# A change to a kernel

A Trainium2 kernel in raw Bass. Each change is traced through the code before it is run; then its result is given, and at the end why.

## The inputs

From the reference program:

~~~python
kernel_name = 'mk_xattn_ffn_d4_seqx_r8_2c4082'
~~~

The reference program's inputs, by name, type and shape:

~~~text
x: float32 [16, 128, 128]
ctx_768: float32 [16, 77, 96]
mask_BxS2_bf1: bool [16, 77]
L0_xattn_Wq: float32 [128, 1024]
L0_xattn_Wkv: float32 [96, 2048]
L0_xattn_Wproj: float32 [1024, 128]
L0_xattn_bproj: float32 [128]
L0_ffn_w_router: float32 [128, 8]
L0_ffn_b_router: float32 [8]
L0_ffn_w1: float32 [8, 128, 512]
L0_ffn_b1: float32 [8, 512]
L0_ffn_w2: float32 [8, 512, 128]
L0_ffn_b2: float32 [8, 128]
L1_xattn_Wq: float32 [128, 1024]
L1_xattn_Wk: float32 [96, 1024]
L1_xattn_Wv: float32 [96, 1024]
L1_xattn_Wo: float32 [1024, 128]
L1_xattn_bo: float32 [128]
L1_ffn_w_gate: int32 [384, 128]
L1_ffn_w_up: int32 [384, 128]
L1_ffn_w_down: int32 [128, 384]
L2_xattn_Wq: float32 [128, 128]
L2_xattn_bq: float32 [128]
L2_xattn_Wkv: float32 [256, 96]
L2_xattn_bkv: float32 [256]
L2_xattn_Wo: float32 [128, 128]
L2_xattn_bo: float32 [128]
L2_ffn_shared_w1: float32 [512, 128]
L2_ffn_shared_w2: float32 [128, 512]
L2_ffn_experts_w1: float32 [8, 512, 128]
L2_ffn_experts_w2: float32 [8, 128, 512]
L2_ffn_gate_w: float32 [8, 128]
L3_xattn_Wq: float32 [128, 128]
L3_xattn_Wk: float32 [96, 128]
L3_xattn_Wv: float32 [96, 128]
L3_xattn_Wo: float32 [128, 128]
L3_ffn_Wg_DN: float32 [128, 8]
L3_ffn_Wl1_ND2H: float32 [8, 128, 512]
L3_ffn_Wl2_NHD: float32 [8, 256, 128]
~~~

## The kernel

This version passes the check below. Parts that the changes do not touch are left out, as marked.

~~~python
import concourse.bass as bass
from concourse import mybir
from contextlib import ExitStack
F32 = mybir.dt.float32
I32 = mybir.dt.int32
U32 = mybir.dt.uint32
U8 = mybir.dt.uint8
ACT = mybir.ActivationFunctionType
ALU = mybir.AluOpType
AX = mybir.AxisListType
ds = bass.ds
P = 128
NB = 16
D = 128
NK = 77
C = 96
H = 16
UH = 4
NU = H // UH
UNITS = NB * NU
UW = UH * NK
KW = H * NK
# ... lines 23 to 33 left out
TILES3 = (NT + (E - 1) * (P - 1)) // P
TILES3 += TILES3 % 2
F0 = 512
F1 = 384
F2 = 512
# ... lines 39 to 59 stand in the diff
def spread(ap, dim, n):
    shape = list(ap.shape)
    assert shape[dim] == 1
    shape[dim] = n
    return ap.broadcast_to(shape)
class Attention:
    def __init__(self, n, wide, scale, bias, mask, wide_n=None, nar_n=None):
# ... lines 67 to 69 left out
        self.x_out = None
# ... lines 71 to 77 left out
class MlpRun:
    def __init__(self, tiles, width, gated, w1, w2, R):
        self.tiles, self.width, self.gated = tiles, width, gated
        self.w1, self.w2, self.R = w1, w2, R
        self.at = self.gates0 = self.rows0 = self.stored0 = 0
# ... lines 83 to 86 left out
class Chain:
    def __init__(self, eng, sem):
        self.eng, self.sem, self.base, self.n = eng, sem, 0, 0
    def link(self, ins):
        ins.then_inc(self.sem, 1)
        self.n += 1
        self.eng.wait_ge(self.sem, self.base + self.n)
    def enter(self, it, steps):
        self.before, self.steps = self.base + self.n, steps
        self.resume(it)
    def resume(self, it):
        self.base, self.n = self.before + it * self.steps, 0
    def leave(self, count):
        assert self.n == self.steps, (self.n, self.steps)
        self.base, self.n = self.before + count * self.steps, 0
class Turns:
    def __init__(self, eng, filled, emptied, banks):
        self.eng, self.filled, self.emptied, self.banks, self.n = eng, filled, emptied, banks, 0
    def bank(self):
        return self.banks[self.n % len(self.banks)]
    def claim(self):
        if self.n >= len(self.banks):
            self.eng.wait_ge(self.emptied, self.n - len(self.banks) + 1)
        return self.bank()
    def fill(self, ins):
        ins.then_inc(self.filled, 1)
        self.n += 1
    def take(self):
        self.eng.wait_ge(self.filled, self.n + 1)
        return self.bank()
# ... lines 117 to 121 left out
def build(nc, A, out, last_layer=8):
    ctx = ExitStack()
    with ctx:
        def sb(name, shape, dt=F32):
            return ctx.enter_context(nc.sbuf_tensor(name, shape, dt))
        def sem(name):
            return ctx.enter_context(nc.semaphore(name))
        psum = ctx.enter_context(nc.psum_tensor("psum", [P, 8 * 512], F32))
        bank = [psum[:, i * 512:(i + 1) * 512] for i in range(8)]
        S_BANK, PT_BANK = bank[0:2], bank[2:4]
        O_BANK, V_BANK, TR_BANK, Y_BANK = bank[4], bank[5], bank[6], bank[7]
        ident = sb("ident", [P, P])
        earlier = sb("earlier", [P, P])
# ... lines 135 to 141 stand in the diff
        steps128 = sb("steps128", [P, E, NB])
        trash = sb("trash", [P, 2, NB])
        X = sb("X", [P, NT])
        XN = sb("XN", [P, NT])
        CT = sb("CT", [C + 1, KW])
        R1 = sb("R1", [P, NB * KW])
        RP = sb("RP", [P, 3840])
        RV = sb("RV", [P, 2 * H * OB])
        RM = sb("RM", [P, H * D])
        RA = sb("RA", [P, 3296])
        RH = sb("RH", [P, 3072])
        RW = sb("RW", [P, 2304])
        wv = sb("wv", [C, H * 64])
# ... lines 155 to 158 left out
        nwo = [sb(f"nwo{i}", [P, D]) for i in range(2)]
# ... lines 160 to 164 left out
        mask8 = sb("mask8", [P, KW], U8)
# ... lines 166 to 187 left out
        rc = {n: sb(f"rc_{n}", [P, NB]) for n in
              "best1 best2 first1 first2 place1 place2 keep1 keep2 gate1 gate2 sum inv diff".split()}
        to_row = [sb(f"to_row{k}", [P, NB], U32) for k in range(2)]
        from_row = [sb(f"from_row{k}", [P, NB], U32) for k in range(2)]
        ec = {n: sb(f"ec_{n}", [P, E]) for n in "count tiles end end2 start".split()}
# ... lines 193 to 197 left out
        T_all = R1
# ... lines 199 to 203 left out
        kbd = [RP[:, i * QW:(i + 1) * QW] for i in range(KBD_RING)]
        vw = [RV[0:NK, i * H * OB:(i + 1) * H * OB].rearrange("k (h e) -> k h e", h=H) for i in range(2)]
        v_keys = [R[0:NK, 0:NB * D].rearrange("k (h b e) -> k h b e", h=H, b=NB) for R in (RH, RV)]
        MT = RM[0:C, :].rearrange("c (h d) -> c h d", h=H)
        kT_all = RM[:, 0:KW]
        ctx_nat = R1[0:NK, 0:NB * C].rearrange("k (b c) -> k b c", b=NB)
        def ra(at, n):
            return RA[:, at:at + n]
        Z = [ra(i * UW, UW) for i in range(2)]
        PR = [ra(2 * UW + i * UW, UW) for i in range(2)]
        PT = [RA[0:NK, 4 * UW + i * 512:4 * UW + (i + 1) * 512].rearrange("k (h q) -> k h q", h=UH) for i in range(2)]
        ON = [ra(4 * UW + 1024 + i * 256, 256) for i in range(2)]
        OT = [ra(4 * UW + 1536 + i * 256, 256).rearrange("p (j q) -> p j q", j=2) for i in range(2)]
        ZN = [ra(i * KW, KW) for i in range(2)]
# ... lines 218 to 225 stand in the diff
        hT0 = [RH[:, i * 1280:(i + 1) * 1280].rearrange("p (f t) -> p f t", f=4) for i in range(2)]
        o0 = [RA[:, i * 384:(i + 1) * 384].rearrange("p (r d) -> p r d", r=3) for i in range(2)]
        b2_rows = RA[:, 768:768 + E * D]
        w1n = RW[:, 0:1152]
        wg1, wu1 = RW[:, 1152:1152 + F1], RW[:, 1152 + F1:1152 + 2 * F1]
        wd1 = RW[:, 1920:2304].rearrange("p (j d) -> p j d", j=3)
        notmask = RW[:, 0:KW]
        hid = [RH[:, i * 512:(i + 1) * 512] for i in range(2)]
        gate = [RH[:, 1024 + i * 384:1024 + (i + 1) * 384] for i in range(2)]
        hidT = [RH[:, 1792 + i * 512:1792 + (i + 1) * 512].rearrange("p (j t) -> p j t", j=4) for i in range(2)]
# ... lines 236 to 238 left out
        shT = [R[:, 0:2048].rearrange("p (f t) -> p f t", f=4) for R in (RP, RH)]
        sh_gate = [RH[:, 2048 + i * 512:2048 + (i + 1) * 512] for i in range(2)]
        w1_2 = R1[:, 0:9 * 512]
        w2_2 = R1[:, 9 * 512:18 * 512]
        nat2 = [R1[:, (18 + i) * 512:(19 + i) * 512] for i in range(4)]
        w1_3 = R1[:, 22 * 512:30 * 512]
        w2_3 = R1[:, 30 * 512:34 * 512]
        rows_d = [nc.dram_tensor(f"rows{i}", [n + (2 * NT if i == 0 else 0), D], F32, kind="Internal")
                  for i, n in enumerate((CAP_ROWS, TILES2 * P, TILES3 * P))]
        outs_d = [nc.dram_tensor(f"outs{i}", [n, D], F32, kind="Internal")
                  for i, n in enumerate((CAP_ROWS, TILES2 * P, TILES3 * P))]
# ... lines 250 to 256 left out
        for n in ("x ctx wqk0 wvo0 wqk1 wvo1 narrow2 narrow3 rowsof misc b2 mlp1 mlp3").split():
# ... lines 258 to 264 left out
        notmask_ready = sem("notmask_ready")
        v_rowed = sem("v_rowed")
        n_kbd, n_vbd = sem("n_kbd"), sem("n_vbd")
        n_xn, n_xT_psum, n_xT = sem("n_xn"), sem("n_xT_psum"), sem("n_xT")
# ... lines 269 to 275 stand in the diff
        o_psum, on_ready = sem("o_psum"), sem("on_ready")
        oT_psum, oT_ready, y_psum = sem("oT_psum"), sem("oT_ready"), sem("y_psum")
        x_done = [sem(f"x_done{i}") for i in range(4)]
        stats_ready = sem("stats_ready")
# ... lines 280 to 291 left out
        sh_psum, sh_gated, sh_ready, so_psum, shared_done = (sem(n) for n in
                                                             "sh_psum sh_gated sh_ready so_psum shared_done".split())
# ... lines 294 to 304 left out
        for L in ATT:
# ... lines 306 to 315 left out
        for R in RT:
# ... lines 317 to 331 left out
        RO3.at = TILES2
# ... lines 333 to 355 left out
        def _(sp):
# ... lines 357 to 429 left out
            if last_layer >= 5:
                sp.wait_ge(emptied, STAGE_END["kv2"])
                for h, k0, k1, c, p0 in PIECES:
                    sp.dma_start(v_rows[p0:p0 + k1 - k0, c, :, :], v_keys[0][k0:k1, h, :, :]).then_inc(v_rowed, 16)
# ... lines 434 to 448 left out
            def load_rows(r):
                R = r.R
                sp.wait_ge(scattered, R.scatter0 + 16 * NB * R.k)
                def one(it, s):
                    if r.at or not isinstance(it, int):
                        sp.wait_ge(mT_psum, r.at + 4 * it + s - 3)
# ... lines 455 to 473 left out
        def _(pool):
            g = nc.gpsimd
            c = Chain(pool, const_step)
            c.link(g.memset(ident[:, :], 0.0))
            g.affine_select(out=ident[:, :], in_=ident[:, :], compare_op=ALU.not_equal, fill=1.0,
                            base=0, pattern=[[-1, P]], channel_multiplier=1).then_inc(ident_ready, 1)
# ... lines 480 to 482 left out
            c.link(g.affine_select(out=earlier[:, :], in_=earlier[:, :], compare_op=ALU.is_ge, fill=1.0,
                                   base=0, pattern=[[-1, P]], channel_multiplier=1))
            c.link(g.memset(headmask[:, :], 1.0))
            c.link(g.affine_select(out=headmask[:, :], in_=headmask[:, :], compare_op=ALU.is_ge, fill=0.0,
                                   base=0, pattern=[[-8, H]], channel_multiplier=1))
            c.link(g.affine_select(out=headmask[:, :], in_=headmask[:, :], compare_op=ALU.is_ge, fill=0.0,
                                   base=7, pattern=[[8, H]], channel_multiplier=-1))
            c.link(g.tensor_copy(slotmask[:, :], headmask[:, 0:4]))
# ... lines 491 to 505 stand in the diff
            c.link(g.iota(tcmp[:, :].bitcast(I32).rearrange("p (t e) -> p t e", e=E), pattern=[[1, TILES2], [0, E]], base=0, channel_multiplier=0))
            c.link(g.tensor_copy(tileno[:, :, :], tcmp[:, :].bitcast(I32).rearrange("p (t e) -> p t e", e=E)))
            c.link(g.iota(ecmp[:, :].bitcast(I32).rearrange("p (e j) -> p e j", e=E), pattern=[[0, E], [P, NB]], base=0, channel_multiplier=0))
            c.link(g.tensor_copy(steps128[:, :, :], ecmp[:, :].bitcast(I32).rearrange("p (e j) -> p e j", e=E)))
            picks = scratch_i[:, 0:2 * NB].rearrange("p (k t) -> p k t", k=2)
            c.link(g.iota(picks, pattern=[[NT, 2], [P, NB]], base=CAP_ROWS, channel_multiplier=1))
# ... lines 512 to 514 left out
            for i, n in enumerate((CAP_ROWS, TILES2 * P, TILES3 * P)):
                view = rows_d[i][0:n, :].rearrange("(t p) d -> p t d", p=P)
                z = spread(zero_tile[:, :].rearrange("p (o d) -> p o d", o=1), 1, n // P)
                pool.dma_start(view, z).then_inc(zeroed, 16)
            def pool_attention(L, R=None):
                def one(it, s, first):
                    b = 2 * it + s
                    if not first:
                        pool.wait_ge(v_psum, L.v0 + 2 * (b - 2) + 2)
                    g.tensor_copy(cts[s][:, :], CT[0:C, ds(b * NK, NK)]).then_inc(cts_ready, 1)
                def pair(it):
                    for s in range(2):
                        one(it, s, False)
                        add_bias(L, 2 * it + s - 2, xn_ready, L.batch0)
                        if R is not None and it + 2 < NB // 2:
                            gather(R, it + 2, s)
                pool.wait_ge(emptied, STAGE_END["ct"])
                if R is not None:
                    gather(R, 0)
                    gather(R, 1)
                one(0, 0, True)
                one(0, 1, True)
                if R is not None:
                    gather(R, 2)
# ... lines 539 to 545 left out
            def add_bias(L, b, normed, base):
                pool.wait_ge(normed, base + b + 1)
                g.tensor_tensor(X[:, ds(b * D, D)], X[:, ds(b * D, D)], bo_rows[L.bias][:, :], ALU.add).then_inc(bias_added, 1)
            def pool_narrow(L, R=None):
                B = L.n0
                def keys(b):
                    if b >= KBD_RING:
                        pool.wait_ge(n_s, 2 * (B + b - KBD_RING + 1))
                    g.tensor_tensor(kbd[b % KBD_RING].rearrange("p (h k) -> p h k", k=NK),
                                    spread(kT_all[:, b * NK:(b + 1) * NK].rearrange("p (o k) -> p o k", o=1), 1, 4),
                                    spread(slotmask[:, :].rearrange("p (h o) -> p h o", o=1), 2, NK),
                                    ALU.mult).then_inc(n_kbd, 1)
                def values(b):
# ... lines 559 to 565 stand in the diff
                pool.wait_ge(so_psum, 4 * (L.nar_n + 1))
                if R is not None:
                    gather(R, 0)
                for b in range(4):
                    keys(b)
                if R is not None:
                    gather(R, 1)
                if L.nar_n == 0:
                    pool.wait_ge(s_psum, 2 * UNITS)
                    for ring in vbd:
                        g.tensor_copy(ring[:, :, :, 8:9], rowmask[:, :, :].rearrange("p c (j o) -> p c j o", o=1))
                pool.wait_ge(v_rowed, 16 * len(PIECES) * (L.nar_n + 1))
                for b in range(NB):
                    values(b)
                    if b + 4 < NB:
                        keys(b + 4)
                    if L.bias is not None:
                        add_bias(L, b, n_xn, B)
                    if R is not None and b + 4 < NB:
                        gather(R, (b + 4) // 2, b % 2)
            def scatter(R):
                pool.wait_ge(zeroed, 16 * 3)
                pool.wait_ge(routed, R.n + 1)
                for t in range(NB):
                    for k in range(R.k):
                        g.indirect_dma_start(R.rows[:, :], bass.IndirectOffsetOnAxis(ap=to_row[k][:, t:t + 1], axis=0),
                                             XN[:, t * D:(t + 1) * D], None).then_inc(scattered, 16)
                pool.wait_ge(scattered, R.scatter0 + 16 * NB * R.k)
            def gather(R, pair, tile=None):
                if pair == 0:
                    for s in range(2):
                        pool.wait_ge(stored[s], STORED_END[R.n])
                first, last = (2 * pair, 2 * pair + 2) if tile is None else (2 * pair + tile, 2 * pair + tile + 1)
                for n in range(R.k * first, R.k * last):
                    t, k, s = n // R.k, n % R.k, n % 4
                    if n >= 4:
                        pool.wait_ge(combined, COMBINE0[R.n] + n - 3)
                    g.indirect_dma_start(got[s][:, :], None, R.outs[0:R.total, :],
                                         bass.IndirectOffsetOnAxis(ap=from_row[k][:, t:t + 1], axis=0)).then_inc(gathered[s], 16)
            def store_rows(r):
                def one(it, s):
                    pool.wait_ge(m2_done, r.at + 2 * it + s + 1)
# ... lines 608 to 640 left out
        def _(pe):
            st = Turns(pe, filled, emptied, bank[0:4])
            mm, tp = nc.tensor.matmul, nc.tensor.transpose
            def prepare_m(n):
# ... lines 645 to 658 left out
                for q in range(4):
                    b = st.claim()
                    for i in range(4):
                        h = 8 * (q // 2) + 2 * i + q % 2
                        at = 64 * (h % 2)
# ... lines 664 to 674 left out
            def pe_attention(L):
                def turn_x(b, s):
# ... lines 677 to 679 left out
                    tp(TR_BANK[:, 0:P], xn[s][:, :], ident[:, :]).then_inc(xnT_psum, 1)
# ... lines 681 to 688 left out
                def scores(U, b, s, u):
                    if u == 0:
                        pe.wait_ge(xnT_ready, L.batch0 + b + 1)
                    if not isinstance(U, int) or U >= 2:
                        pe.wait_ge(z_ready, L.unit0 + U - 1)
                    mm(S_BANK[u % 2][:, 0:UW], xnT[s][:, :], T_all[:, ds(b * KW + u * UW, UW)],
                       start=True, stop=True).then_inc(s_psum, 1)
# ... lines 696 to 702 left out
                def weigh(U, b, s, u):
                    pe.wait_ge(pT_ready, L.unit0 + U + 1)
                    if u == 0:
                        pe.wait_ge(v_ready, L.v0 + 2 * b + 2)
                    if not isinstance(U, int) or U >= 1:
                        pe.wait_ge(on_ready, L.on0 + U)
                    for i in range(UH):
                        h = u * UH + i
                        last = mm(O_BANK[:, i * OB:(i + 1) * OB], PT[u % 2][:, i, :], vw[s][:, h, :], start=True, stop=True)
                    last.then_inc(o_psum, 1)
                def project(U, b, s, u):
                    pe.wait_ge(oT_ready, L.oT0 + U + 1)
                    if u == 0 and (not isinstance(b, int) or b > 0):
                        pe.wait_ge(L.x_out, b)
                    for j in range(2):
                        last = mm(Y_BANK[:, 0:D], OT[u % 2][:, j, :], wo[:, 2 * u + j, :],
                                  start=(u == 0 and j == 0), stop=(u == NU - 1 and j == 1))
                    if u == NU - 1:
                        last.then_inc(y_psum, 1)
                def steps(it):
                    for k in range(2 * NU):
                        U = 2 * NU * it + k
# ... lines 725 to 737 left out
                        if a := stage(3):
# ... lines 739 to 746 left out
                            for j in range(2):
                                last = tp(TR_BANK[:, j * P:(j + 1) * P], ON[u % 2][:, j * P:(j + 1) * P], ident[:, :])
                            last.then_inc(oT_psum, 1)
                        if a := stage(4):
                            project(*a)
# ... lines 752 to 769 left out
                    steps(it)
                steps(NB // 2 - 1)
                steps(NB // 2)
            def pe_narrow(L):
# ... lines 774 to 804 stand in the diff
                    if m >= 2:
                        pe.wait_ge(n_pT, m - 1)
                    for i, ch in enumerate(range(*GROUPS[g])):
                        at = CHUNK_AT[ch]
                        last = tp(bank[4 + m % 2][:, i * P:(i + 1) * P], ZN[b % 2][:, at:at + P], ident[:, :])
                    last.then_inc(n_pT_psum, 1)
                def weigh(b, g):
                    pe.wait_ge(n_pT, 3 * (B + b) + g + 1)
                    if g == 0:
                        pe.wait_ge(n_vbd, B + b + 1)
# ... lines 815 to 863 stand in the diff
                for q in range(4):
                    b = st.claim()
                    for i in range(4):
                        t = 4 * q + i
                        pe.wait_ge(xn_kept, NB * n + t + 1)
                        last = tp(b[:, i * P:(i + 1) * P], XN[:, t * D:(t + 1) * D], ident[:, :])
                    st.fill(last)
            def pe_route(R, n):
                turn_all(n)
                for t in range(NB):
                    if t % 4 == 0:
                        pe.wait_ge(emptied, STAGE_END[f"xn{n}"] - 3 + t // 4)
                    last = mm(TR_BANK[:, t * E:(t + 1) * E], xnT_all[:, t * P:(t + 1) * P], wr[R.n][:, :], start=True, stop=True)
                last.then_inc(logits_psum, 1)
            def pe_shared(S):
                def first(g):
                    for f in range(S.nf):
                        p = S.nf * g + f
                        rhs = xnT_all[:, g * 512:(g + 1) * 512]
                        if S.gate:
                            if p >= 2:
                                pe.wait_ge(sh_ready, S.parts0 + p - 1)
                            mm(bank[2 * (p % 2)][:, :], S.gate(f), rhs, start=True, stop=True).then_inc(sh_psum, 1)
                            mm(bank[2 * (p % 2) + 1][:, :], S.w1(f), rhs, start=True, stop=True).then_inc(sh_psum, 1)
                        else:
                            if p >= 4:
                                pe.wait_ge(sh_ready, S.parts0 + p - 3)
                            mm(bank[p % 4][:, :], S.w1(f), rhs, start=True, stop=True).then_inc(sh_psum, 1)
# ... lines 892 to 906 left out
            def pe_rank(R):
# ... lines 908 to 910 left out
                mm(bank[5][:, 0:NB * E], ones[:, :], both, start=True, stop=True).then_inc(ranked, 1)
            def pe_mlp(r):
# ... lines 913 to 916 left out
                def turn(it, s):
# ... lines 918 to 921 left out
                    if r.at or not isinstance(it, int) or i > 0:
                        pe.wait_ge(mT_ready, r.at + i)
                    tp(tr[:, 0:P], row_in[s][:, :], ident[:, :]).then_inc(mT_psum, 1)
                def expert(it, s):
                    return pe.value_load(texp_i[0:1, ds(4 * it + s, 1)], min_val=0, max_val=E - 1)
                def first(it, s, e):
                    i = 4 * it + s
                    pe.wait_ge(mT_ready, r.at + i + 1)
                    if not isinstance(it, int) or i >= 2:
                        pe.wait_ge(h_ready, r.at + i - 1)
                    mm(h_bank[s % 2][0][:, :], mxT[s % 2][:, :], r.w1[:, ds(e * 512, 512)], start=True, stop=True).then_inc(m1_psum, 1)
                def turn_h(it, s):
                    i = 4 * it + s
                    pe.wait_ge(h_ready, r.at + i + 1)
                    if not isinstance(it, int) or i >= 2:
                        pe.wait_ge(hT_ready, r.at + i - 1)
# ... lines 938 to 940 left out
                def second(it, s, e):
                    i = 4 * it + s
                    pe.wait_ge(hT_ready, r.at + i + 1)
                    if not isinstance(it, int) or i > 0:
                        pe.wait_ge(m2_done, r.at + i)
# ... lines 946 to 1101 left out
            if last_layer >= 7:
                pe.wait_ge(m2_done, RO2.at + RO2.tiles)
# ... lines 1104 to 1112 left out
        def _(act):
            st = Turns(act, filled, emptied, bank[0:4])
            a = nc.scalar.activation
            def copy(o, i):
                return a(o, i, ACT.Copy)
# ... lines 1118 to 1134 left out
            def act_attention(L):
                def turned_x(b, s):
                    act.wait_ge(xnT_psum, L.batch0 + b + 1)
                    copy(xnT[s][:, :], TR_BANK[:, 0:P]).then_inc(xnT_ready, 1)
                def values(b, s, half):
                    act.wait_ge(v_psum, L.v0 + 2 * b + half + 1)
                    copy(vw[s][:, half * 8:half * 8 + 8, 0:64], V_BANK[0:NK, :].rearrange("k (h e) -> k h e", h=8)).then_inc(v_ready, 1)
                def steps(it):
                    for k in range(2 * NU):
                        U = 2 * NU * it + k
# ... lines 1145 to 1150 left out
                        if t := stage(1):
                            V, b, u = t
                            act.wait_ge(pT_psum, L.unit0 + V + 1)
                            copy(PT[u % 2], PT_BANK[u % 2][0:NK, :].rearrange("k (h q) -> k h q", h=UH)).then_inc(pT_ready, 1)
                        if t := stage(3):
                            V, b, u = t
                            act.wait_ge(oT_psum, L.oT0 + V + 1)
                            copy(OT[u % 2], TR_BANK[:, 0:256].rearrange("p (j q) -> p j q", j=2)).then_inc(oT_ready, 1)
# ... lines 1159 to 1167 left out
                        if u == 1:
                            turned_x(b1, s1)
# ... lines 1170 to 1172 left out
                turned_x(0, 0)
# ... lines 1174 to 1180 left out
            def act_narrow(L):
                B = L.n0
                def turned_x(b):
                    act.wait_ge(n_xT_psum, B + b + 1)
                    copy(xnT[b % 2][:, :], TR_BANK[:, 0:P]).then_inc(n_xT, 1)
                def query(b):
                    act.wait_ge(n_q_psum, B + b + 1)
                    if L.n == 2:
                        a(qT[b % 2][:, :], TR_BANK[:, 0:P], ACT.Identity, bias=bq2[:, 0:1]).then_inc(n_q, 1)
                    else:
                        copy(qT[b % 2][:, :], TR_BANK[:, 0:P]).then_inc(n_q, 1)
                def exps(b, half):
                    act.wait_ge(n_z, 2 * (B + b) + half + 1)
                    z = ZN[b % 2][:, half * 2 * QW:(half + 1) * 2 * QW]
                    a(z, z, ACT.Exp, scale=L.scale).then_inc(n_p, 1)
                def turned_p(b, g):
                    m = 3 * (B + b) + g
# ... lines 1198 to 1203 stand in the diff
                act.preload_act_table(ACT.Exp)
                for b in range(2):
                    turned_x(b)
                    query(b)
# ... lines 1208 to 1225 stand in the diff
                    st.empty(copy(xnT_all[:, q * 512:(q + 1) * 512], b[:, :]))
            def act_route(R):
                turned_all()
                act.wait_ge(exps_in, R.n + 1)
# ... lines 1230 to 1233 left out
            def act_shared(S):
                act.preload_act_table(ACT.Silu)
                for p in range(4 * S.nf):
                    g, f = p // S.nf, p % S.nf
                    if S.gate:
                        act.wait_ge(sh_psum, S.products0 + 2 * p + 1)
                        a(sh_gate[p % 2], bank[2 * (p % 2)][:, :], ACT.Silu).then_inc(sh_gated, 1)
                    else:
# ... lines 1242 to 1244 left out
                        a(shT[g % 2][:, f, :], bank[p % 4][:, :], ACT.Silu).then_inc(sh_ready, 1)
            def act_mlp(r):
                w, nj = r.width, r.width // P
                h_bank = [[bank[0], bank[1]], [bank[2], bank[3]]]
                def turned(it, s):
                    i = 2 * it + s
                    act.wait_ge(mT_psum, r.at + i + 1)
                    if not isinstance(it, int) or it > 0:
                        act.wait_ge(m1_psum, r.at + i - 1)
                    copy(mxT[s][:, :], TR_BANK[:, 0:P]).then_inc(mT_ready, 1)
                def bend(it, s):
                    i = 2 * it + s
                    act.wait_ge(m1_psum, r.at + i + 1)
                    if r.gated:
                        if not isinstance(it, int) or it > 0:
                            act.wait_ge(h_ready, r.at + i - 1)
                        a(gate[s][:, 0:w], h_bank[s][0][:, w:2 * w], ACT.Silu).then_inc(g_ready, 1)
                    else:
                        if not isinstance(it, int) or it > 0:
                            act.wait_ge(hT_psum, r.at + i - 1)
# ... lines 1265 to 1277 left out
            def narrow_kv(L):
                if L.n0:
                    act.wait_ge(n_kbd, L.n0)
# ... lines 1281 to 1300 left out
            if last_layer >= 2:
# ... lines 1302 to 1317 left out
                def bend0(it, s):
                    e = 2 * it + s
                    for f in range(4):
# ... lines 1321 to 1323 left out
                        a(hT0[s][:, f, :], bank[f][:, 0:CAP], ACT.Gelu, bias=b1c[:, ds(4 * e + f, 1)]).then_inc(h0_ready, 1)
# ... lines 1325 to 1345 left out
            if last_layer >= 7:
                narrow_kv(ATT[3])
                act.wait_ge(emptied, STAGE_END["kv3"])
                for h, k0, k1, c, p0 in PIECES:
                    act.dma_start(v_rows[p0:p0 + k1 - k0, c, :, :], v_keys[1][k0:k1, h, :, :]).then_inc(v_rowed, 16)
# ... lines 1351 to 1368 left out
        def _(dve):
            v = nc.vector
            c = Chain(dve, dve_step)
            tt, ts, stt = v.tensor_tensor, v.tensor_scalar, v.scalar_tensor_tensor
# ... lines 1373 to 1375 left out
            def norm_stats(it, ready):
                ready(2 * it + 1)
                for s in range(2):
                    xb = X[:, ds((2 * it + s) * D, D)]
# ... lines 1380 to 1400 left out
            def norm_apply(it, free, to):
                free()
                for s in range(2):
                    xb = X[:, ds((2 * it + s) * D, D)]
# ... lines 1405 to 1414 left out
            def norm_group(b0, nb, normed, parts=(0, 1)):
                if 0 in parts:
# ... lines 1417 to 1432 left out
                    c.link(ts(ve, g_mv[:, 0:nb, 1], EPS, None, ALU.add))
                    c.link(ts(r.bitcast(I32), ve.bitcast(I32), -0.5, RSQRT_MAGIC, ALU.mult, ALU.add))
                if 1 in parts:
                    ve, r, t = g_ve[:, 0:nb], g_r[:, 0:nb], g_t[:, 0:nb]
                    for _ in range(3):
                        c.link(stt(t, r, -0.5, r, ALU.mult, ALU.mult))
                        c.link(tt(t, t, ve, ALU.mult))
                        c.link(stt(r, t, 1.5, r, ALU.add, ALU.mult))
                    for i in range(nb):
                        at = (b0 + i) * D
                        ts(XN[:, at:at + D], X[:, at:at + D], g_mv[:, i, 0:1], g_r[:, i:i + 1],
                           ALU.subtract, ALU.mult).then_inc(normed, 1)
            NORM_GROUPS = ((0, 2), (2, 2), (4, 4), (8, 4), (12, 4))
            def dve_narrow(L):
                n, B = L.nar_n, L.n0
                R = RT[1] if L.mask else None
                def combine(b):
                    for k in range(2):
                        j = 2 * (b % 2) + k
                        dve.wait_ge(gathered[j], 16 * (COMBINE0[R.n] // 4 + b // 2 + 1))
                        xb = X[:, b * D:(b + 1) * D]
                        stt(xb, got[j][:, :], rc[f"gate{k + 1}"][:, b:b + 1], xb, ALU.mult, ALU.add).then_inc(combined, 1)
                        dve.wait_ge(combined, COMBINE0[R.n] + 2 * b + k + 1)
                    v.tensor_copy(carry[:, :], ln_mv[:, 0, 0:1])
                def softmax(b, half):
                    dve.wait_ge(n_s, 2 * (B + b) + half + 1)
                    src = psum[:, half * 1024:(half + 1) * 1024].rearrange("p (u x) -> p u x", u=2)[:, :, 0:QW]\
# ... lines 1460 to 1483 stand in the diff
                todo = {}
                if R is not None:
                    for b0, nb in NORM_GROUPS[2:]:
                        for i in range(nb):
                            todo.setdefault(b0 - 6 + i // 2, []).append((combine, (b0 + i,)))
                        todo.setdefault(b0 - 4, []).append((norm_group, (b0, nb, n_xn, (0,))))
                        todo.setdefault(b0 - 3, []).append((norm_group, (b0, nb, n_xn, (1,))))
                    for b0, nb in NORM_GROUPS[:2]:
                        for i in range(nb):
                            combine(b0 + i)
                        norm_group(b0, nb, n_xn)
# ... lines 1495 to 1507 stand in the diff
                sl = L.unit0
                def norm(it, part=None):
                    def ready(n):
                        if L.n > 0:
# ... lines 1512 to 1526 left out
                def add_y(b):
                    dve.wait_ge(y_psum, L.batch0 + b + 1)
                    if L.bias is not None:
                        dve.wait_ge(bias_added, L.b0 + b + 1)
                    xb = X[:, ds(b * D, D)]
                    tt(xb, xb, Y_BANK[:, 0:D], ALU.add).then_inc(L.x_out, 1)
                    dve.wait_ge(L.x_out, b + 1)
                    v.tensor_copy(carry[:, :], ln_mv[:, 0, 0:1])
                    v.bn_stats(all_stats[:, ds(b, 1), :].rearrange("p o s -> p (o s)"), xb).then_inc(stats_ready, 1)
                def steps(it):
                    for k in range(2 * NU):
                        U = 2 * NU * it + k
# ... lines 1539 to 1543 left out
                        if not isinstance(U, int) or U < UNITS:
# ... lines 1545 to 1548 left out
                            tt(Z[u % 2].rearrange("p (h k) -> p h k", h=UH), src,
                               spread(mx[u % 2][:, :].rearrange("p (h o) -> p h o", o=1), 2, NK), ALU.subtract).then_inc(z_ready, 1)
# ... lines 1551 to 1597 left out
            def route(R, at):
# ... lines 1599 to 1615 left out
                if n != 1:
                    c.link(v.tensor_reduce(rc["best1"][:, :], score[:, :, :], AX.X, ALU.max))
                    tt(work[:, :, :], score[:, :, :], rows(rc["best1"]), ALU.subtract).then_inc(exps_in, 1)
# ... lines 1619 to 1631 left out
                if R.k == 2:
                    c.link(stt(cum[:, :, :], pick1[:, :, :], BELOW_ALL, score[:, :, :], ALU.mult, ALU.add))
                    pick(cum, rc["best2"], rc["first2"], pick2)
                    tt(both[:, :, :], pick1[:, :, :], pick2[:, :, :], ALU.add).then_inc(picked, 1)
                else:
                    v.tensor_copy(both[:, :, :], pick1[:, :, :]).then_inc(picked, 1)
                if n == 1:
                    tt(rc["diff"][:, :], rc["best2"][:, :], rc["best1"][:, :], ALU.subtract).then_inc(exps_in, 1)
# ... lines 1640 to 1653 left out
                if n > 0:
# ... lines 1655 to 1662 left out
                    end = s_
# ... lines 1664 to 1697 left out
            def combine_pair(R, it, js=range(4)):
                for j in js:
                    b, k = 2 * it + j // 2, j % 2
                    dve.wait_ge(gathered[j], 16 * (COMBINE0[R.n] // 4 + it + 1))
                    xb = X[:, ds(b * D, D)]
                    stt(xb, got[j][:, :], rc[f"gate{k + 1}"][:, ds(b, 1)], xb, ALU.mult, ALU.add).then_inc(combined, 1)
                    dve.wait_ge(combined, COMBINE0[R.n] + 4 * it + j + 1)
            def combine_last():
                for t in range(NB):
                    s = t % 4
                    dve.wait_ge(gathered[s], 16 * ((COMBINE0[2] + t) // 4 + 1))
                    xb = X[:, t * D:(t + 1) * D]
                    tt(xb, got[s][:, :], xb, ALU.add).then_inc(combined, 1)
            def dve_shared(S, then=None):
                def multiply(g):
                    for f in range(S.nf):
# ... lines 1714 to 1718 left out
                        tt(shT[g % 2][:, f, :], bank[2 * (p % 2) + 1][:, :], sh_gate[p % 2], ALU.mult).then_inc(sh_ready, 1)
                def add(g):
                    dve.wait_ge(so_psum, S.groups0 + g + 1)
                    for t in range(4):
                        xb = X[:, (4 * g + t) * D:(4 * g + t + 1) * D]
                        tt(xb, xb, bank[6 + g % 2][:, t * D:(t + 1) * D], ALU.add).then_inc(shared_done, 1)
# ... lines 1725 to 1734 left out
            def dve_mlp(r):
# ... lines 1736 to 1738 left out
                def multiply(it, s):
                    i = 2 * it + s
                    dve.wait_ge(g_ready, r.gates0 + i + 1)
                    if not isinstance(it, int) or it > 0:
                        dve.wait_ge(hT_psum, r.at + i - 1)
                    tt(hid[s][:, 0:w], h_bank[s][0][:, 0:w], gate[s][:, 0:w], ALU.mult).then_inc(h_ready, 1)
                def turned(it, s):
                    i = 2 * it + s
                    dve.wait_ge(hT_psum, r.at + i + 1)
                    if not isinstance(it, int) or it > 0:
                        dve.wait_ge(m2_psum, r.at + i - 1)
                    v.tensor_copy(hidT[s][:, 0:nj, :], t_bank[s][:, 0:w].rearrange("p (j t) -> p j t", j=nj)).then_inc(hT_ready, 1)
                def finish(it, s):
                    i = 2 * it + s
                    dve.wait_ge(m2_psum, r.at + i + 1)
# ... lines 1754 to 1775 left out
            if last_layer >= 2:
                route(RT[0], 0)
                def finish0(it, s):
# ... lines 1779 to 1785 left out
                    tt(o0[s][0:n, 2, :], bank[4 + s][0:n, 256:384], b2_rows[0:n, ds(e * D, D)], ALU.add).then_inc(o0_ready, 1)
# ... lines 1787 to 1800 left out
            if last_layer >= 5:
                ts(notmask, mask8[:, :], -1.0, MASKED, ALU.add, ALU.mult).then_inc(notmask_ready, 1)
# ... lines 1803 to 1838 left out
~~~

## The check

Each version is built for the chip and then run in the instruction-level simulator with its race detector on. The run must end, and the outputs must be finite and agree with the reference within bounds. A version can fail by a data race, a semaphore race, a deadlock, NaN or inf, wrong values, a read of memory that it has not written, or a refusal by the build. The simulator fills memory that was never written with NaN and refuses most reads of bytes that still belong to an earlier tile.

## Change 1, to the kernel above

~~~diff
--- before.py
+++ after.py
@@ -39,21 +39,25 @@
 F3 = 256
 T_CHUNKS = ((0, 6), (6, 11), (11, 16))
 OB = 65
-CHUNKS = -(-KW // P)
-CHUNK_AT = [min(c * P, KW - P) for c in range(CHUNKS)]
-FIRST_HEAD = [c * P // NK for c in range(CHUNKS)]
+HALF = KW // 2
+HEADS = H // 2
+PER_HALF = -(-HALF // P)
+CHUNKS = 2 * PER_HALF
+CHUNK_AT = [c // PER_HALF * HALF + min(c % PER_HALF * P, HALF - P) for c in range(CHUNKS)]
 VB = 9
-VH = 3
+VW = HEADS * VB
 GROUPS = ((0, 4), (4, 8), (8, CHUNKS))
 QW = 4 * NK
-KBD_RING, VBD_RING = 8, 4
+KBD_RING, VBD_RING = 8, 3
 def head_pieces():
     pieces = []
     for h in range(H):
-        r = h * NK
-        while r < (h + 1) * NK:
-            end = min((h + 1) * NK, (r // P + 1) * P)
-            pieces.append((h, r - h * NK, end - h * NK, r // P, r - CHUNK_AT[r // P]))
+        half, r = h // HEADS, h % HEADS * NK
+        first = r
+        while r < first + NK:
+            end = min(first + NK, (r // P + 1) * P)
+            c = half * PER_HALF + r // P
+            pieces.append((h, r - first, end - first, c, half * HALF + r - CHUNK_AT[c]))
             r = end
     return pieces
 PIECES = head_pieces()
@@ -135,7 +139,7 @@
         ones = sb("ones", [P, P])
         headmask = sb("headmask", [P, H])
         slotmask = sb("slotmask", [P, 4])
-        rowmask = sb("rowmask", [P, CHUNKS, VH])
+        rowmask = sb("rowmask", [P, CHUNKS, HEADS])
         v_rows = sb("v_rows", [P, CHUNKS, NB, 8])
         desc8 = sb("desc8", [P, NB, E])
         tileno = sb("tileno", [P, TILES2, E])
@@ -218,8 +222,9 @@
         PTn = [RH[:, i * 512:(i + 1) * 512] for i in range(3)]
         ONn = [RH[:, 1536 + i * P:1536 + (i + 1) * P] for i in range(2)]
         OTn = [RH[:, 1792 + i * P:1792 + (i + 1) * P] for i in range(2)]
-        vbd = [R1[:, 34 * 512 + i * CHUNKS * VH * VB:34 * 512 + (i + 1) * CHUNKS * VH * VB]
-               .rearrange("p (c j x) -> p c j x", c=CHUNKS, j=VH) for i in range(VBD_RING)]
+        OSn = [RH[0:VW, 2048 + i * 256:2048 + (i + 1) * 256] for i in range(2)]
+        vbd = [R1[:, 34 * 512 + i * CHUNKS * VW:34 * 512 + (i + 1) * CHUNKS * VW]
+               .rearrange("p (c j x) -> p c j x", c=CHUNKS, j=HEADS) for i in range(VBD_RING)]
         rows0 = RA[:, 0:CAP_ROWS].rearrange("p (t d) -> p t d", d=D)
         w1s = [RW[:, i * 512:(i + 1) * 512] for i in range(2)]
         w2s = [RW[:, 1024 + i * 512:1024 + (i + 1) * 512].rearrange("p (f d) -> p f d", f=4) for i in range(2)]
@@ -269,7 +274,7 @@
         n_q_psum, n_q = sem("n_q_psum"), sem("n_q")
         n_s, n_z, n_p = sem("n_s"), sem("n_z"), sem("n_p")
         n_pT_psum, n_pT = sem("n_pT_psum"), sem("n_pT")
-        n_o, n_on, n_oT_psum, n_oT, n_y = (sem(n) for n in "n_o n_on n_oT_psum n_oT n_y".split())
+        n_o, n_os, n_ob, n_on, n_oT_psum, n_oT, n_y = (sem(n) for n in "n_o n_os n_ob n_on n_oT_psum n_oT n_y".split())
         v_psum, v_ready = sem("v_psum"), sem("v_ready")
         s_psum, z_ready, p_ready = sem("s_psum"), sem("z_ready"), sem("p_ready")
         pT_psum, pT_ready = sem("pT_psum"), sem("pT_ready")
@@ -491,15 +496,16 @@
             for i in range(1, 4):
                 c.link(g.tensor_tensor(slotmask[:, :], slotmask[:, :], headmask[:, 4 * i:4 * i + 4], ALU.add))
             c.link(g.memset(rowmask[:, :, :], 1.0))
-            for i, h in enumerate(FIRST_HEAD):
+            for i in range(CHUNKS):
+                at = CHUNK_AT[i] - i // PER_HALF * HALF
                 c.link(g.affine_select(out=rowmask[:, i, :], in_=rowmask[:, i, :], compare_op=ALU.is_ge, fill=0.0,
-                                       base=CHUNK_AT[i] - h * NK, pattern=[[-NK, VH]], channel_multiplier=1))
+                                       base=at, pattern=[[-NK, HEADS]], channel_multiplier=1))
                 c.link(g.affine_select(out=rowmask[:, i, :], in_=rowmask[:, i, :], compare_op=ALU.is_ge, fill=0.0,
-                                       base=h * NK + NK - 1 - CHUNK_AT[i], pattern=[[NK, VH]], channel_multiplier=-1))
-            last = CHUNKS - 1
-            c.link(g.affine_select(out=rowmask[:, last, :], in_=rowmask[:, last, :], compare_op=ALU.is_ge, fill=0.0,
-                                   base=CHUNK_AT[last] - last * P, pattern=[[0, VH]], channel_multiplier=1))
-            c.link(g.memset(v_rows[:, last, :, :], 0.0))
+                                       base=NK - 1 - at, pattern=[[NK, HEADS]], channel_multiplier=-1))
+            for i in (PER_HALF - 1, CHUNKS - 1):
+                c.link(g.affine_select(out=rowmask[:, i, :], in_=rowmask[:, i, :], compare_op=ALU.is_ge, fill=0.0,
+                                       base=HALF - PER_HALF * P, pattern=[[0, HEADS]], channel_multiplier=1))
+                c.link(g.memset(v_rows[:, i, :, :], 0.0))
             scratch_i = texp_i
             c.link(g.iota(tcmp[:, 0:NB * E].bitcast(I32).rearrange("p (t e) -> p t e", e=E), pattern=[[0, NB], [-1, E]], base=8, channel_multiplier=0))
             c.link(g.tensor_copy(desc8[:, :, :], tcmp[:, 0:NB * E].bitcast(I32).rearrange("p (t e) -> p t e", e=E)))
@@ -559,7 +565,7 @@
                     if b >= VBD_RING:
                         pool.wait_ge(n_o, B + b - VBD_RING + 1)
                     g.tensor_tensor(vbd[b % VBD_RING][:, :, :, 0:8],
-                                    spread(v_rows[:, :, b, :].rearrange("p c (o e) -> p c o e", o=1), 2, VH),
+                                    spread(v_rows[:, :, b, :].rearrange("p c (o e) -> p c o e", o=1), 2, HEADS),
                                     spread(rowmask[:, :, :].rearrange("p c (j o) -> p c j o", o=1), 3, 8),
                                     ALU.mult).then_inc(n_vbd, 1)
                 pool.wait_ge(emptied, STAGE_END[f"kv{L.n}"])
@@ -774,31 +780,30 @@
                 n, B = L.nar_n, L.n0
                 def turn_x(b):
                     pe.wait_ge(n_xn, B + b + 1)
-                    if b == 1:
-                        pe.wait_ge(n_q, B + 1)
-                    elif b > 2:
-                        pe.wait_ge(n_oT, B + b - 2)
+                    if 0 < b < 4:
+                        pe.wait_ge(n_q, B + b)
+                    elif b >= 4:
+                        pe.wait_ge(L.x_out, b - 3)
                     tp(TR_BANK[:, 0:P], XN[:, b * D:(b + 1) * D], ident[:, :]).then_inc(n_xT_psum, 1)
                 def query(b):
                     pe.wait_ge(n_xT, B + b + 1)
                     mm(TR_BANK[:, 0:P], nwq[n][:, :], xnT[b % 2][:, :], start=True, stop=True).then_inc(n_q_psum, 1)
-                def scores(b, half):
-                    if half == 0:
-                        pe.wait_ge(n_q, B + b + 1)
-                        pe.wait_ge(n_kbd, B + b + 1)
+                def scores(b):
+                    pe.wait_ge(n_q, B + b + 1)
+                    pe.wait_ge(n_kbd, B + b + 1)
                     if b > 0:
-                        pe.wait_ge(n_z, 2 * (B + b - 1) + half + 1)
-                    quads = (2 * half, 2 * half + 1)
+                        pe.wait_ge(n_z, 2 * (B + b))
                     if L.mask:
-                        for u in quads:
+                        for u in range(4):
                             at = 32 * u
                             out_of = spread(notmask[at:at + 1, b * NK:(b + 1) * NK].rearrange("p (o k) -> p o k", o=1), 1, 4)
                             mm(bank[u][:, 0:QW], ones[at:at + 1, :], out_of, start=True, stop=False, tile_position=(at, 0))
-                    for u in quads:
+                    for u in range(4):
                         at = 32 * u
                         last = mm(bank[u][:, 0:QW], qT[b % 2][at:at + 32, :], kbd[b % KBD_RING][at:at + 32, :],
                                   start=not L.mask, stop=True, tile_position=(at, 0))
-                    last.then_inc(n_s, 1)
+                        if u % 2 == 1:
+                            last.then_inc(n_s, 1)
                 def turn_p(b, g):
                     m = 3 * (B + b) + g
                     pe.wait_ge(n_p, 2 * (B + b) + (1 if g == 0 else 2))
@@ -815,49 +820,56 @@
                         if b > 0:
                             pe.wait_ge(n_on, B + b)
                     for i, ch in enumerate(range(*GROUPS[g])):
-                        nh = min(VH, H - FIRST_HEAD[ch])
-                        last = mm(bank[7][:, FIRST_HEAD[ch] * VB:(FIRST_HEAD[ch] + nh) * VB], PTn[g][:, i * P:(i + 1) * P],
-                                  vbd[b % VBD_RING][:, ch, 0:nh, :].rearrange("p j x -> p (j x)"),
-                                  start=(ch == 0), stop=(ch == CHUNKS - 1), skip_group_check=True)
+                        half = ch // PER_HALF
+                        last = mm(bank[7][0:VW, half * P:(half + 1) * P],
+                                  vbd[b % VBD_RING][:, ch, :, :].rearrange("p j x -> p (j x)"), PTn[g][:, i * P:(i + 1) * P],
+                                  start=(ch % PER_HALF == 0), stop=(ch % PER_HALF == PER_HALF - 1))
                     if g == 2:
                         last.then_inc(n_o, 1)
+                def turn_back(b):
+                    pe.wait_ge(n_os, B + b + 1)
+                    for half in range(2):
+                        last = tp(bank[7][:, 256 + half * VW:256 + (half + 1) * VW], OSn[b % 2][:, half * P:(half + 1) * P],
+                                  ident[0:VW, 0:VW])
+                    last.then_inc(n_ob, 1)
                 def turn_o(b):
                     pe.wait_ge(n_on, B + b + 1)
-                    pe.wait_ge(n_q, B + min(b + 3, NB))
+                    if b + 3 < NB:
+                        pe.wait_ge(n_q, B + b + 4)
+                    else:
+                        pe.wait_ge(L.x_out, b)
                     tp(TR_BANK[:, 0:P], ONn[b % 2], ident[:, :]).then_inc(n_oT_psum, 1)
                 def project(b):
                     pe.wait_ge(n_oT, B + b + 1)
-                    pe.wait_ge(n_z, 2 * (B + min(b + 2, NB)))
-                    if b == NB - 1:
-                        pe.wait_ge(L.x_out, NB - 1)
-                    mm(bank[3][:, 384:512], OTn[b % 2], nwo[n][:, :], start=True, stop=True).then_inc(n_y, 1)
+                    mm(TR_BANK[:, P:2 * P], OTn[b % 2], nwo[n][:, :], start=True, stop=True).then_inc(n_y, 1)
                 if L.mask:
                     pe.wait_ge(notmask_ready, 1)
                 for b in range(2):
                     turn_x(b)
                     query(b)
-                scores(0, 0)
-                scores(0, 1)
+                scores(0)
                 for t in range(NB + 1):
                     if t < NB:
                         turn_p(t, 0)
-                        if t + 1 < NB:
-                            scores(t + 1, 0)
                     if t > 0:
-                        turn_o(t - 1)
-                        project(t - 1)
-                    if t + 1 < NB:
-                        scores(t + 1, 1)
+                        turn_back(t - 1)
                     if t + 2 < NB:
                         turn_x(t + 2)
+                    if t + 1 < NB:
+                        scores(t + 1)
+                    if t + 2 < NB:
+                        query(t + 2)
                     if t < NB:
                         turn_p(t, 1)
                         turn_p(t, 2)
+                    if t > 0:
+                        turn_o(t - 1)
+                    if t < NB:
                         weigh(t, 0)
-                    if t + 2 < NB:
-                        query(t + 2)
+                        weigh(t, 1)
+                    if t > 0:
+                        project(t - 1)
                     if t < NB:
-                        weigh(t, 1)
                         weigh(t, 2)
                 pe.wait_ge(L.x_out, NB)
             def turn_all(n):
@@ -1198,6 +1210,9 @@
                     act.wait_ge(n_pT_psum, m + 1)
                     w = (GROUPS[g][1] - GROUPS[g][0]) * P
                     copy(PTn[g][:, 0:w], bank[4 + m % 2][:, 0:w]).then_inc(n_pT, 1)
+                def sums(b):
+                    act.wait_ge(n_o, B + b + 1)
+                    copy(OSn[b % 2], bank[7][0:VW, 0:2 * P]).then_inc(n_os, 1)
                 def turned_o(b):
                     act.wait_ge(n_oT_psum, B + b + 1)
                     copy(OTn[b % 2], TR_BANK[:, 0:P]).then_inc(n_oT, 1)
@@ -1208,18 +1223,21 @@
                 for t in range(NB + 1):
                     if t < NB:
                         exps(t, 0)
+                    if t > 0:
+                        sums(t - 1)
+                    if t < NB:
                         turned_p(t, 0)
-                    if t > 0:
-                        turned_o(t - 1)
+                    if t + 2 < NB:
+                        turned_x(t + 2)
                     if t < NB:
                         exps(t, 1)
                     if t + 2 < NB:
-                        turned_x(t + 2)
+                        query(t + 2)
                     if t < NB:
                         turned_p(t, 1)
                         turned_p(t, 2)
-                    if t + 2 < NB:
-                        query(t + 2)
+                    if t > 0:
+                        turned_o(t - 1)
             def turned_all():
                 for q in range(4):
                     b = st.take()
@@ -1460,24 +1478,20 @@
                         .rearrange("p u (h k) -> p u h k", k=NK)
                     m = mx16[b % 2][:, 8 * half:8 * half + 8].rearrange("p (u h) -> p u h", u=2)
                     c.link(v.tensor_reduce(m, src, AX.X, ALU.max))
-                    if half == 1 and b >= 2:
-                        add_y(b - 2)
                     dst = ZN[b % 2][:, half * 2 * QW:(half + 1) * 2 * QW].rearrange("p (u h k) -> p u h k", u=2, k=NK)
                     tt(dst, src, spread(m.rearrange("p u (h o) -> p u h o", o=1), 3, NK), ALU.subtract).then_inc(n_z, 1)
                 def normalise(b):
-                    dve.wait_ge(n_o, B + b + 1)
-                    o = bank[7][:, 0:H * VB].rearrange("p (h x) -> p h x", x=VB)
+                    dve.wait_ge(n_ob, B + b + 1)
+                    o = bank[7][:, 256:256 + H * VB].rearrange("p (h x) -> p h x", x=VB)
                     c.link(v.reciprocal(rs16[:, :], o[:, :, 8]))
                     tt(ONn[b % 2].rearrange("p (h e) -> p h e", e=8), o[:, :, 0:8],
                        spread(rs16[:, :].rearrange("p (h o) -> p h o", o=1), 2, 8), ALU.mult).then_inc(n_on, 1)
                 def add_y(b):
                     dve.wait_ge(n_y, B + b + 1)
-                    if b + 2 < NB:
-                        dve.wait_ge(n_s, 2 * (B + b + 3))
                     if L.bias is not None:
                         dve.wait_ge(bias_added, L.b0 + b + 1)
                     xb = X[:, b * D:(b + 1) * D]
-                    tt(xb, xb, bank[3][:, 384:512], ALU.add).then_inc(L.x_out, 1)
+                    tt(xb, xb, TR_BANK[:, P:2 * P], ALU.add).then_inc(L.x_out, 1)
                     dve.wait_ge(L.x_out, b + 1)
                     v.tensor_copy(carry[:, :], ln_mv[:, 0, 0:1])
                     v.bn_stats(all_stats[:, b, :], xb).then_inc(stats_ready, 1)
@@ -1495,13 +1509,14 @@
                 for t in range(-2, NB + 1):
                     if 0 <= t < NB:
                         softmax(t, 0)
+                    if t >= 2:
+                        add_y(t - 2)
+                    if 0 <= t < NB:
+                        softmax(t, 1)
                     if t > 0:
                         normalise(t - 1)
-                    if 0 <= t < NB:
-                        softmax(t, 1)
                     for part, about in todo.get(t, ()):
                         part(*about)
-                add_y(NB - 2)
                 add_y(NB - 1)
             NORM_PARTS = {1: (0, 1), 2: (2,), 3: (3, 4)}
             def dve_attention(L):
~~~

### Trace

1. Hunks in order.
   - Constants: `HALF`=616, `HEADS`=8, `PER_HALF`=5, `CHUNKS`=10, new `CHUNK_AT`, `VW`=72, `VBD_RING` 4 to 3, and `head_pieces`.
   - `rowmask` becomes [128, 10, 8].
   - New `OSn` views in `RH`; `vbd` slots in `R1` widen from 270 to 720 columns.
   - New semaphores `n_os`, `n_ob`.
   - Pool constants: `affine_select` on `rowmask`, memset of two `v_rows` chunks.
   - Pool `values`: spread 8 instead of 3.
   - PE `pe_narrow`: waits of `turn_x`, merged `scores(b)`, `weigh` with swapped operands into `bank[7]`, new `turn_back`, `turn_o` waits, `project` into `TR_BANK`, loop order.
   - ACT: new `sums`, loop order.
   - DVE: `normalise` reads `bank[7]` from column 256, `add_y` reads `TR_BANK`, loop order.

2. Chunk arithmetic. `CHUNK_AT` is 0, 128, 256, 384, 488, 616, 744, 872, 1000, 1104. Head 6 runs over rows 462..538 of half 0 and is cut at 512; its tail goes to chunk 4 at partition 512-488=24. Head 8 has r=0, chunk 5, p0=616-616=0. Each half has 8+4 pieces, so there are 24, and the wait uses `16 * len(PIECES)`. Partitions 0..23 of chunks 4 and 9 receive no piece, but `g.memset(v_rows[:, i, :, :], 0.0)` covers both, and base=616-640=-24 zeroes their mask rows. The mask for slot j keeps 77j <= at+p <= 77j+76. This is consistent.

3. Does `vbd` still fit in `R1`? It starts at 17408 and takes 3*720=2160, ending at 19568; `R1` has 19712 columns. `w1_3` and `w2_3` end at 17408. `T_all` shares the bytes, and the first ring write follows `pool.wait_ge(s_psum, 2 * UNITS)`, closing the overlap with the wide scores. `OSn` takes `RH` columns 2048..2559, above `OTn` and above `v_keys[0]`, which ends at 2048.

4. PE operands. `weigh` uses stationary [128, 72] and moving [128, 128], output [72, 128] in `bank[7]`. The group of half 0 (chunks 0..4) is finished before half 1 starts at chunk 5. Does the second start destroy the first? The Trainium skill's PSUM page says `first_mm` clears bits and not data, and half 0 no longer accumulates, so its sums stay. `turn_back` transposes [72, 128] with `ident[0:VW, 0:VW]` into columns 256..399 after `n_os`. `normalise` waits for `n_ob` and reads 16*9 columns from 256. The next `weigh(b, 0)` waits `n_on` at B+b, so DVE is finished with the bank.

5. `TR_BANK`, shared by X, query, O and Y. `project(t-1)` follows `n_oT`, so ACT has finished its copy. `turn_x(t+2)` waits `x_out` at t-1, meaning `add_y(t-2)` is done with columns 128..255. For b=3, at t=1, no projection has been issued yet. At the tail `turn_o(b)` waits `x_out` at b. No collision appears here.

6. Ring depth on Pool. `values(b)` has `if b >= VBD_RING: pool.wait_ge(n_o, B + b - VBD_RING + 1)`. The value is right for reuse: slot 0 is taken again at b=3 after `n_o` >= B+1. Formerly the first such wait was at b=4. What else on Pool is queued behind the new wait at b=3? In the loop `values(b)` comes first, then `keys(b + 4)`, `add_bias`, and last `gather(R, (b + 4) // 2, b % 2)`. At b=3 that is pair 3, tile 1, so tile 2*3+1=7, n=14 and 15, slots 2 and 3. Gathers 0 and 1 before the loop cover tiles 0..3; b=0, 1, 2 give tiles 4, 5, 6. Tile 7 is therefore gathered only after the wait for `n_o` >= B+1.

7. Who needs tile 7, and when? On the masked layer `dve_narrow` sets `R = RT[1]` and combines inside the loop. For group (4, 4), `todo.setdefault(b0 - 6 + i // 2, [])` puts combine(4), combine(5) at t=-2 and combine(6), combine(7) at t=-1. `combine(7)` waits `gathered[2]` and `gathered[3]` at 16*(COMBINE0//4 + 3 + 1), the fourth increment of each slot. Slot 2 is used by n=2, 6, 10, 14, so the fourth is n=14, tile 7. DVE stops at t=-1 until Pool has passed `values(3)`.

8. Can `n_o` reach B+1 meanwhile? `n_o` is incremented by `weigh(0, 2)` on PE. `weigh` waits `n_pT`, filled by ACT after `turn_p`; `turn_p` waits `n_p`; `exps(0, half)` waits `n_z` at 2*B+half+1. Only DVE `softmax(0, half)` increments `n_z`, and `if 0 <= t < NB` first admits it at t=0, after the t=-1 work. So the circle is: DVE `combine(7)` waits for Pool's tile 7 gather, Pool waits at `values(3)` for `n_o`, PE waits for `n_p`, ACT waits for `n_z`, and DVE has not reached `softmax(0)`.

9. Might another path supply the increments? `gathered` slots are incremented in `gather`, and DVE's threshold counts from `COMBINE0[R.n]`, so earlier layers' increments are already in the base. The `pool_narrow` call is left out, but its `R` parameter has `gather` counts that exactly match the combines in `dve_narrow`. `B` does not help: if the masked layer were the second narrow one, the wait would be B+1 with the prior layer having brought `n_o` only to B. With four slots, `values(3)` had no wait, and tile 7 went out before any softmax; that is the removed slack.

10. Is the same circle met later too? `combine(11)` sits at t=3 and needs Pool b=7, whose `values(7)` now waits `n_o` >= B+5, batch 4's sums, requiring `softmax(4)` at t=4. With the old depth the wait was B+4, which batch 3 supplies. So it is a second closed circle behind the first, and confirms the depth was exact.

11. Weighing. Layout, masks, transposes and bank handovers close. The ring of three closes a four-engine wait cycle on every schedule at t=-1 of the masked narrow layer, before any of its output exists. The forecast is a deadlock.

Verdict before the run: it deadlocks (chance of passing: 3 in 100).

### Result

The version deadlocked.

~~~text
DeadlockException: Deadlock detected!
simulate(): machine quiescent with 20 timeline(s) still parked — deadlock:
  core 0 I-11084: parked on SemWait { wait: SyncWait { sync_type: semaphore, id: 179, ant_name: Some("gathered2"), wait_mode: sem_ge_imm, wait_value: Some(192), wait_reg: None }, receive_overhead_ns: 7 }
  core 0 I-1144: parked on SemWait { wait: SyncWait { sync_type: semaphore, id: 142, ant_name: Some("n_o"), wait_mode: sem_ge_imm, wait_value: Some(17), wait_reg: None }, receive_overhead_ns: 35 }
  core 0 I-270: parked on SemWait { wait: SyncWait { sync_type: semaphore, id: 172, ant_name: Some("scattered"), wait_mode: sem_ge_imm, wait_value: Some(1280), wait_reg: None }, receive_overhead_ns: 0 }
  core 0 I-5448: parked on SemWait { wait: SyncWait { sync_type: semaphore, id: 139, ant_name: Some("n_p"), wait_mode: sem_ge_imm, wait_value: Some(33), wait_reg: None }, receive_overhead_ns: 12 }
  core 0 I-8341: parked on SemWait { wait: SyncWait { sync_type: semaphore, id: 138, ant_name: Some("n_z"), wait_mode: sem_ge_imm, wait_value: Some(33), wait_reg: None }, receive_overhead_ns: 8 }
[cut]
~~~

## Trying a fix

Steps 6 to 8 found this. `gathered2` at 192 is `combine(7)`'s twelfth slot fill, `n_o` at 17 is `values(3)` with B=16, and `n_p` and `n_z` at 33 are PE and ACT for batch 0. The message is cut. A fourth slot would overrun `R1`.

~~~diff
--- before.py
+++ after.py
@@ -583,4 +583,6 @@
                 pool.wait_ge(v_rowed, 16 * len(PIECES) * (L.nar_n + 1))
                 for b in range(NB):
+                    if R is not None and b + 4 < NB:
+                        gather(R, (b + 4) // 2, b % 2)
                     values(b)
                     if b + 4 < NB:
@@ -588,6 +590,4 @@
                     if L.bias is not None:
                         add_bias(L, b, n_xn, B)
-                    if R is not None and b + 4 < NB:
-                        gather(R, (b + 4) // 2, b % 2)
             def scatter(R):
                 pool.wait_ge(zeroed, 16 * 3)
~~~

Tile 7 now goes out before `values(3)`, needing only `combine(5)` from t=-2. Tile 11 follows `values(6)`, whose `n_o` wait of B+4 is met by batch 3; tile 15 follows `values(10)` and batch 7. The new risk is a gather holding back `values(b)`, but `combine(b + 2)` always comes early enough. Ring size and slot guards stay. A hidden fault in the masked layer's remainder, unseen so far, is the main doubt. Chance of passing: 88 in 100.

The patched version passed the check.

The run confirms that moving `gather` ahead of `values(b)` cures the circle with three slots kept; the patched version was not run on a chip. It adds an order: `values(b)` now stands behind that trip's `combined` waits. "needing only `combine(5)`" is true of tile 7's own `combined` wait; Pool's queue also passes `v_rowed` before it. The change's other hunks passed together, none proven alone.

## Why change 1 failed

The rule comes from the code: each queue runs its waits in program order, so an item of that queue that is needed before a ring slot can be freed, directly or through other engines, must be issued before the wait for that slot. The late `gather` also stands in the original kernel. There a `VBD_RING` of 4 protected it, since `values(3)` had no wait. A chip would hang too (not run), because no increment exists that could break the circle.

The trace in hindsight. Steps 6 to 8 decided it, and they hold. Step 9's conditional, that the masked layer is the second narrow one, is settled by the message. The step rested on the left-out `pool_narrow` call, and its words on matching counts were a guess, which the message supports. Step 10's second circle, `combine(11)` at t=3 behind `values(7)` at B+5, is absent from the patched version: the last `values` wait ahead of its gather for tile 11 is that of `values(6)`, and that asks for B+4. The failing run stopped at the first circle, so the message does not show the second. Steps 2 to 5 found no fault, and the patched version keeps those lines.

To carry over. When a ring is made shallower, find each trip whose wait for a free slot is new or now asks for a later release, and list what that queue issues after the wait, in that trip and in later ones. Then check whether freeing the slot needs any of those items first, directly or through another engine.
